# A change to a kernel

A Trainium2 kernel in raw Bass. Each change is traced through the code before it is run; then its result is given, and at the end why.

## The inputs

From the reference program:

~~~python
kernel_name = 'mk_recurrent_d1_jaxref_r4_c70a21'
~~~

The reference program's inputs, by name, type and shape:

~~~text
L0_attn_x: float32 [4, 1024, 256]
L0_attn_W_q: float32 [256, 256]
L0_attn_W_k: float32 [256, 256]
L0_attn_W_v: float32 [256, 256]
L0_attn_W_o: float32 [256, 256]
L0_ffn_wqkv: float32 [2, 256, 1536]
L0_ffn_q_scale: float32 [2, 64]
L0_ffn_k_scale: float32 [2, 64]
L0_ffn_wo: float32 [2, 512, 256]
L0_ffn_ln_g: float32 [2, 256]
L0_ffn_ln_b: float32 [2, 256]
L0_ffn_w1: float32 [2, 256, 1364]
L0_ffn_b1: float32 [2, 1364]
L0_ffn_w2: float32 [2, 682, 256]
L0_ffn_b2: float32 [2, 256]
~~~

## The kernel

This version passes the check below. Parts that the changes do not touch are left out, as marked.

~~~python
import numpy as np
import concourse.bass as bass
from concourse import mybir
from contextlib import ExitStack
F32 = mybir.dt.float32
F32R = mybir.dt.float32r
BF16 = mybir.dt.bfloat16
ALU = mybir.AluOpType
ACT = mybir.ActivationFunctionType
AX = mybir.AxisListType
P = 128
D = 256
KD = D // P
BATCH, SEQ = 4, 1024
TOK = BATCH * SEQ
TILES = TOK // P
TPB = SEQ // P
SUP = 4
SUPERS = TILES // SUP
ST_ROWS = BATCH * (SEQ + 1)
CH, CD = 16, 16
GH = 4
CG = CH // GH
CS = CD ** -0.5
VW = 32
# ... lines 26 to 28 left out
SLOTS = 3
LOADS = 2 * len(PAIRS) + 1
LAYERS = 2
LH, LD = 8, 64
# ... lines 33 to 37 left out
NEG = -1e30
# ... lines 39 to 42 left out
ONE = 1
BIG = 3e38
def stage_row(stage, tile):
    if isinstance(tile, tuple):
# ... lines 47 to 51 left out
def stack_transfers(K, QKP, VA, n, u):
    qs, ks, vin, _, _ = K.stacks
# ... lines 54 to 58 left out
    return out + [(vin[:, u], VA[n // CG, n % CG])]
def phase_project(nc, K, x, X, QKP, VA, wqk, wv):
    FIRST_AT, FIRST_TURNS = 2, 4
    with ExitStack() as c:
        sb = lambda n, s, d: c.enter_context(nc.sbuf_tensor(n, s, d))
        ps = lambda n, s, d: c.enter_context(nc.psum_tensor(n, s, d))
        mine = []
        def sem(name):
            mine.append(c.enter_context(nc.semaphore(name)))
            return mine[-1]
# ... lines 69 to 79 left out
        parts = sb("p1_parts", [P, CG, 3, SUP * P], BF16)
        rest = sb("p1_rest", [P, CG, SUP * P], F32)
        vst = sb("p1_vst", [P, 2, CG, SUP, GH * CD], F32)
# ... lines 83 to 90 left out
        xn_stored, part_stored, v_stored = K.stored
# ... lines 92 to 97 left out
        block = c.enter_context(nc.Block())
        def steps(e, first, step):
            first()
            for s in range(SUPERS):
                step(s, s % 2, s // 2, s == SUPERS - 1)
        @block.sync
        def _(sp):
            sp.dma_start(xin[:, 0], x_t[0]).then_inc(x_loaded[0], 16)
# ... lines 106 to 111 stand in the diff
                sp.dma_start(X[bass.ds(row, SUP * P), :].rearrange("(n p) d -> p n d", p=P),
                             xn[:, j]).then_inc(xn_stored[j], 16)
            def rest_of(s, j, it):
                for g in range(CG):
# ... lines 116 to 121 stand in the diff
                if turn == 0:
                    sp.wait_ge(part_stored[0], ONE + 2 * 16)
                    for i in range(2):
                        sp.wait_ge(v_stored[i], ONE + 16)
# ... lines 126 to 144 stand in the diff
                pool.sem_inc(K.passed, 1)
                pool.tensor_scalar(ve[:, j], mv[:, j, :, 1], 1e-5, None, ALU.add).then_inc(ve_ready, 1)
                pool.wait_ge(ve_ready, ONE + s + 1)
                pool.tensor_tensor(rstd[:, j], ve[:, j], K.mhalf[:, 0:SUP], ALU.pow).then_inc(rstd_ready, 1)
            def step(s, j, it, final):
                for g in range(CG):
# ... lines 151 to 158 stand in the diff
                pool.wait_ge(masked, ONE + 8)
                pool.affine_select(out=K.later[:, 512 - P:512], in_=K.later[:, 512 - P:512], compare_op=ALU.is_ge,
                                   fill=NEG, base=0, pattern=[[-1, P]], channel_multiplier=1).then_inc(masked, 1)
                pool.wait_ge(masked, ONE + 9)
            def window_masks():
# ... lines 164 to 166 left out
                for kind in range(3):
                    own = kind // 2
                    pool.affine_select(out=m[:, kind, own], in_=m[:, kind, own], compare_op=ALU.is_ge, fill=NEG,
                                       base=0, pattern=[[-1, P]], channel_multiplier=1).then_inc(masked, 1)
                    prev = m[:, kind, 1 - own]
                    if kind:
                        pool.affine_select(out=prev, in_=prev, compare_op=ALU.is_ge, fill=NEG,
                                           base=0, pattern=[[1, P]], channel_multiplier=-1).then_inc(masked, 1)
                    else:
                        pool.memset(prev, NEG).then_inc(masked, 1)
            def first():
                rstd_of(0, 0)
                rstd_of(1, 1)
                window_masks()
                causal_presets()
            steps(pool, first, step)
        @block.scalar
        def _(act):
            act.wait_ge(w_loaded, ONE + 32)
            act.activation(whi[:, :, :], wst[:, :, :], ACT.Copy).then_inc(w_hi, 1)
            def hi_of(s, j):
                act.wait_ge(t_ready, ONE + s + 1)
                act.activation(thi[:, j], pT[:, :, :], ACT.Copy).then_inc(t_hi, 1)
            def step(s, j, it, final):
                for g in range(CG):
                    u = s * CG + g
                    act.wait_ge(q_ready, ONE + u + 1)
                    act.wait_ge(part_stored[g], ONE + s * 16)
                    act.activation(parts[:, g, 0], pQ[:, g], ACT.Copy).then_inc(part0, 1)
                    act.wait_ge(rest_ready, ONE + CG + u + 1)
                    act.activation(parts[:, g, 1], rest[:, g], ACT.Copy).then_inc(part1, 1)
                    if g == CG - 2 and not final:
                        hi_of(s + 1, 1 - j)
# ... lines 200 to 206 stand in the diff
                dve.wait_ge(x_loaded[j], ONE + (it + 1) * 16)
                for n in range(SUP):
                    dve.bn_stats(stt[:, j, n], xin[:, j, n]).then_inc(stats, 1)
                dve.wait_ge(stats, ONE + s * SUP + SUP)
                dve.sem_inc(K.passed, 1)
                for n in range(SUP):
                    dve.bn_aggr(mv[:, j, n], stt[:, j, n]).then_inc(mv_ready, 1)
# ... lines 214 to 218 left out
                                            ALU.subtract, ALU.mult)
                ins.then_inc(xn_ready, 1)
            def lo_of(s, j):
                dve.wait_ge(t_hi, ONE + s + 1)
                dve.tensor_tensor(tlo[:, j], pT[:, :, :], thi[:, j].bitcast(F32), ALU.subtract).then_inc(t_lo, 1)
# ... lines 224 to 233 stand in the diff
                        normalise(s + 1, 1 - j, it + j)
                    u = s * CG + g
# ... lines 236 to 241 stand in the diff
                    dve.wait_ge(v_ready, ONE + s * 2 + v + 1)
                    if v == 0:
# ... lines 244 to 255 stand in the diff
                    for n in range(SUP):
                        ins = pe.transpose(pT[:, k, n * P:(n + 1) * P], xn[:, j, n, k * P:(k + 1) * P], K.ident[:, :])
                ins.then_inc(t_ready, 1)
            def first():
                transposes(0, 0)
                pe.wait_ge(w_split, ONE + 1)
            def step(s, j, it, final):
                pe.wait_ge(t_lo, ONE + s + 1)
                for g in range(CG):
                    pe.wait_ge(rest_ready, ONE + s * CG + g + 1)
# ... lines 266 to 270 left out
                    if g == CG - 2 and not final:
# ... lines 272 to 280 left out
                    if o == 1:
                        ins.then_inc(v_ready, 1)
            steps(pe, first, step)
def phase_causal(nc, K, QKP, VA, AO):
    ITERS = BATCH * CG
# ... lines 286 to 294 stand in the diff
    DIAGONAL = [k for k, (half, j) in enumerate(STEPS) if j // (TPB // 2) == half]
    SHIFT_STEP = 9
    OUT_STEP = 5
    LATE_STEP = 1
    SPREAD_AT = 2
    RJ = NJ + 3
    HALF = SEQ // 2
    def plan(started, more):
        at, chunk, index = [], NEARLY, NJ + NEARLY + (not started) - (0 if more else NEARLY)
        for k in range(NSTEP):
            todo = []
            if more == 2:
                todo += [("early", i) for i in range(*EARLY.get(k, (0, 0)))]
            if more:
                for _ in range(PER[k]):
# ... lines 310 to 317 left out
            at.append([(index + i, *t) for i, t in enumerate(todo)])
            index += len(todo)
        return at, index
    def span(k):
        half, j = STEPS[k]
        q0 = max(half * HALF, j * P)
        return q0, (half + 1) * HALF - q0
    with ExitStack() as c:
        sb = lambda n, s, d: c.enter_context(nc.sbuf_tensor(n, s, d))
        ps = lambda n, s, d: c.enter_context(nc.psum_tensor(n, s, d))
        mine = []
        def sem(name):
            mine.append(c.enter_context(nc.semaphore(name)))
            return mine[-1]
        qs, ks, vin, va, loaded = K.stacks
# ... lines 333 to 337 left out
        shift = sb("ca_shift", [2 * GH, SEQ], BF16)
# ... lines 339 to 346 left out
        shifted = [sem(f"ca_shifted{i}") for i in range(SLOTS)]
        ring_full, ring_free = sem("ca_ring_full"), sem("ca_ring_free")
        min_done, hi_done, split_done = sem("ca_min_done"), sem("ca_hi_done"), sem("ca_split_done")
        s_ready, p_ready, pv_done = sem("ca_s_ready"), sem("ca_p_ready"), sem("ca_pv_done")
# ... lines 351 to 353 left out
        ao_t = AO.rearrange("(b f t p) (g c) -> b f g p t c", b=BATCH, f=2, p=P, g=CG)
        block = c.enter_context(nc.Block())
        def run(e, first, step):
            first()
            for n in range(ITERS):
                step(n, n % SLOTS, n // SLOTS, n > 0, min(ITERS - 1 - n, 2))
        @block.gpsimd
        def _(pool):
            for u in range(SLOTS):
# ... lines 363 to 367 left out
            def spread(u, it):
                pool.wait_ge(loaded[u % SLOTS], ONE + (it + 1 + u // SLOTS) * LOADS * 16)
                pool.sem_inc(K.passed, 1)
                pool.tensor_copy(va[:, u % SLOTS].rearrange("p t (h w) -> p t h w", w=VW)[:, :, :, 0:CD],
                                 vin[:, u % SLOTS].rearrange("p t (h d) -> p t h d", d=CD)).then_inc(va_ready, 1)
# ... lines 373 to 375 left out
            def step(n, u, it, started, more):
                for i, k in enumerate(DIAGONAL):
                    if i == SPREAD_AT and more:
                        spread(u + 1, it)
                    for pair in range(2):
                        p = pr[:, k % 2, pair, :, 0:P]
                        pool.wait_ge(p_ready, ONE + 2 + n * 2 * NSTEP + 2 * k + pair + 1)
                        pool.sem_inc(K.passed, 1)
                        pool.affine_select(out=p, in_=p, compare_op=ALU.is_ge, fill=0.0, base=0,
                                           pattern=[[0, 2], [1, P]], channel_multiplier=-1).then_inc(cut, 1)
            run(pool, lambda: None, step)
        @block.sync
        def _(sp):
            def load(n, u):
                xn_stored, part_stored, v_stored = K.stored
                sp.wait_ge(part_stored[n % CG], ONE + (n // CG + 1) * 2 * 16)
                for i in range(2):
                    sp.wait_ge(v_stored[i], ONE + (n // CG + 1) * 16)
                for transfer in stack_transfers(K, QKP, VA, n, u):
                    sp.dma_start(*transfer).then_inc(loaded[u], 16)
# ... lines 396 to 400 left out
            def store(n, half, jobs):
                sp.wait_ge(ring_free, ONE + RING + jobs)
                sp.dma_start(ao_t[n // CG, half, n % CG], att[:, half].rearrange("p t h d -> p t (h d)"))\
                  .then_inc(att_stored[half], 16)
            def first():
                for n in range(1, SLOTS):
                    load(n, n)
# ... lines 408 to 420 stand in the diff
                sp.wait_ge(att_stored[half], ONE + ITERS * 16)
        @block.tensor
        def _(pe):
            def ring(job, n):
                pe.wait_ge(ring_free, ONE + n * RJ + job + 1)
# ... lines 426 to 433 left out
            def load_wait(u, it):
                pe.wait_ge(loaded[u % SLOTS], ONE + (it + 1 + u // SLOTS) * LOADS * 16)
            def turn_shift(n, job):
                pe.wait_ge(split_done, ONE + n + 1)
                view = ring(*job)[0:2 * GH, :].bitcast(BF16)
                for i in range(TPB):
                    ins = pe.transpose(view[:, i * P:(i + 1) * P], nms[:, i].rearrange("p a h -> p (a h)"),
                                       K.identb[:, :])
                ins.then_inc(ring_full, 1)
            def scores(n, u, k, pair):
                half, j = STEPS[k]
                q0, w = span(k)
                pe.wait_ge(p_ready, ONE + n * 2 * NSTEP + 2 * k + pair + 1)
# ... lines 447 to 450 left out
                ins.then_inc(s_ready, 1)
            def weighted(n, u, k):
# ... lines 453 to 455 left out
                pe.wait_ge(p_ready, ONE + 2 + n * 2 * NSTEP + 2 * k + 2)
# ... lines 457 to 468 left out
            def turn_out(n, half, job):
                pe.wait_ge(ot_copied, ONE + n * 2 + half + 1)
                bank = ring(*job)
                for t in range(SUP):
                    ins = pe.transpose(bank[:, t * P:(t + 1) * P], ot[:, half, t * P:(t + 1) * P], K.ident[:, :])
# ... lines 474 to 482 left out
            def step(n, u, it, started, more):
                at, _ = plan(started, more)
                def do(jobs):
                    for job, kind, which in jobs:
                        if kind == "max":
                            maxima(which, n + 1, (u + 1) % SLOTS, (job, n))
                        elif kind == "early":
                            if which == 0:
                                load_wait(u + 2, it)
                            maxima(which, n + 2, (u + 2) % SLOTS, (job, n))
                        elif kind == "shift":
                            turn_shift(n + 1, (job, n))
                        else:
                            turn_out(n - which, which, (job, n))
                if not started:
# ... lines 498 to 512 stand in the diff
        @block.scalar
        def _(act):
            def step(n, u, it, started, more):
                for k in range(NSTEP):
                    q0, w = span(k)
                    for pair in range(2):
                        act.wait_ge(s_ready, ONE + n * 2 * NSTEP + 2 * k + pair + 1)
                        act.wait_ge(pv_done, ONE + n * NSTEP + max(k - 1, 0))
                        act.activation(pr[:, k % 2, pair, :, 0:w], pS[:, pair, :, 0:w], ACT.Exp,
                                       scale=CS).then_inc(p_ready, 1)
                    if k == 0 and started:
                        copy_out(n - 1, 1)
                    if k == TPB // 2:
                        copy_out(n, 0)
            def copy_out(n, half):
                act.wait_ge(pv_done, ONE + n * NSTEP + (TPB // 2, NSTEP)[half])
# ... lines 529 to 531 left out
            copy_out(ITERS - 1, 1)
        @block.vector
        def _(dve):
            start_at_one(dve, mine)
            def take_max(idx, job):
# ... lines 537 to 545 left out
                else:
                    dve.tensor_reduce(mx[:, i, h, ch:ch + 1], pR[jb % RING][:, 0:w], AX.X, ALU.max,
# ... lines 548 to 576 left out
            def step(n, u, it, started, more):
                at, _ = plan(started, more)
                for job, kind, which in sum(at, []):
                    if kind == "early":
                        take_max(which, (job, n))
                    elif kind == "max":
                        take_max(which, (job, n))
                        if which == NJ - 1:
                            split(n + 1, n * RJ + job + 1)
                    elif kind == "shift":
                        dve.wait_ge(shifted[u], ONE + (it + 1) * 2 * 16)
                        take_shift((job, n))
                    else:
                        take_out(n - which, which, (job, n))
            dve.sem_inc(ring_free, RING)
            run(dve, first, step)
            take_out(ITERS - 1, 1, (NJ + 2, ITERS - 1))
def load_h(sp, F, layer, X, s, j):
    r0 = (2 * layer + 1) * ST_ROWS + s * SUP * P + s * SUP // TPB + 1
    for cols, first in ((slice(0, P), r0), (slice(P, D), r0 - 1)):
        sp.dma_start(F.hh[:, j, :, cols], X[bass.ds(first, SUP * P), cols].rearrange("(n p) d -> p n d", p=P))\
# ... lines 598 to 600 left out
def phase_window(nc, K, W, F, layer, X, wqkv, wo, qk_scales, w1):
# ... lines 602 to 605 left out
    base, masks = K.base, K.masks
    S = W.sems
    g0 = layer * NW
    def steps(e, step):
        with e.Fori(0, NW // 4 - 1) as it:
            for j in range(4):
                step(it * 4 + j, j, it)
        for j in range(4):
            step(NW - 4 + j, j, NW // 4 - 1)
    def ahead(w, j, it, n):
        if isinstance(w, int) and w + n >= NW:
# ... lines 617 to 623 left out
    with nc.Block() as block:
        @block.sync
        def _(sp):
            def load(w, j, it):
                r0 = stage_row(2 * layer, w)
                sp.dma_start(xt[:, j], X[bass.ds(r0, P), :]).then_inc(S["x_loaded"][j], 16)
                sp.dma_start(hs[:, j], X[bass.ds(r0 - 1, P), P:D]).then_inc(S["x_loaded"][j], 16)
            load(0, 0, 0)
            load(1, 1, 0)
# ... lines 633 to 636 left out
            for w in range(2, 4):
                load(w, w, 0)
            def start_feed():
# ... lines 640 to 653 left out
                for i in range(2):
                    load_h(sp, F, layer, X, i, i)
            def step(w, j, it):
                if isinstance(w, int) and w == NW - 4:
                    start_feed()
                sp.wait_ge(S["x1_ready"], ONE + 2 + g0 + w + 1)
                sp.dma_start(X[bass.ds(stage_row(2 * layer + 1, w), P), :], x1[:, j % 2])\
                  .then_inc(S["x1_stored"][j % 2], 16)
                nxt = ahead(w, j, it, 4)
                if nxt:
                    load(*nxt)
            steps(sp, step)
# ... lines 666 to 668 left out
        @block.gpsimd
        def _(pool):
# ... lines 671 to 675 left out
            def inverse_norm(w, j, it):
# ... lines 677 to 680 left out
                pool.tensor_tensor(rs[:, j % 2], ssc[:, :], K.mhalf[:, :], ALU.pow).then_inc(S["rs_ready"], 1)
# ... lines 682 to 694 left out
            pool.tensor_tensor(tab[:, :].rearrange("p t f d -> p t (f d)"), base[:, :].rearrange("p t f d -> p t (f d)"),
# ... lines 696 to 703 left out
            def step(w, j, it):
                nxt = ahead(w, j, it, 2)
                if nxt:
                    pool.wait_ge(S["pn_ready"], ONE + 2 * (g0 + w) + 2)
                rope(nxt)
            steps(pool, step)
        @block.scalar
        def _(act):
# ... lines 712 to 790 left out
            steps(act, step)
        @block.vector
        def _(dve):
# ... lines 794 to 808 left out
            def sum_squares(w, j, it):
                dve.wait_ge(S["sq_ready"], ONE + g0 + w + 1)
                dve.wait_ge(S["ssc_ready"], ONE + g0 + w)
                dve.tensor_reduce(ss[:, j % 2], sq[:, :].rearrange("p (h d) -> p h d", d=LD), AX.X, ALU.add)\
# ... lines 813 to 820 left out
            def maxima(w, t, hf):
                dve.wait_ge(S["s_ready"], ONE + 2 * (g0 + w) + hf + 1)
# ... lines 823 to 885 left out
        @block.tensor
        def _(pe):
            def turn_h(w, j, it):
# ... lines 889 to 891 left out
                pe.transpose(pX[:, 3, 0:P], xt[:, j, 0:P], K.ident[:, :])
                pe.transpose(pX[:, 3, P:D], hs[:, j], K.ident[:, :]).then_inc(S["t_ready"], 1)
            def project(w, j, it):
                pe.wait_ge(S["t_lo"], ONE + g0 + w + 1)
                for z in range(3):
# ... lines 897 to 902 left out
                    else:
                        pe.wait_ge(S["qt_copied"], ONE + g0 + w)
                        pe.wait_ge(S["v_copied"], ONE + g0 + w)
                        if isinstance(w, int) and w == 0:
                            pe.wait_ge(S["t_lo"], ONE + g0 + 2)
                    cols = slice(z * INNER, (z + 1) * INNER)
                    if isinstance(w, int) and w == 0:
# ... lines 910 to 915 left out
            def turn_p(w, j, it, ch, bank):
                pe.wait_ge(S["pn_ready"], ONE + 2 * (g0 + w) + ch // 2 + 1)
                for hh in range(2):
                    for s in range(2):
                        o = (2 * hh + s) * P
                        ins = pe.transpose(pX[:, bank, o:o + P], pn[:, 2 * ch + hh, s * P:(s + 1) * P], K.ident[:, :])
# ... lines 922 to 935 left out
            def attend(w, j, it):
                last = min(w + 3, NW) if isinstance(w, int) else w + 3
# ... lines 938 to 957 left out
            def turn_k(w, j, it):
                last = min(w + 2, NW) if isinstance(w, int) else w + 2
                pe.wait_ge(S["qkn_ready"], ONE + g0 + w + 1)
                pe.wait_ge(S["q_copied"], ONE + g0 + last)
                for ch in range(4):
                    ins = pe.transpose(pX[:, 1, ch * P:(ch + 1) * P], qkn[:, INNER + ch * P:INNER + (ch + 1) * P],
                                       K.ident[:, :])
                ins.then_inc(S["kt_ready"], 1)
            def turn_q(w, j, it):
                last = min(w + 2, NW) if isinstance(w, int) else w + 2
# ... lines 968 to 980 left out
            def score(w, j, it, hf):
# ... lines 982 to 992 left out
                ins.then_inc(S["s_ready"], 1)
# ... lines 994 to 1005 left out
            def step(w, j, it):
                a1, a2, a3 = (ahead(w, j, it, n) for n in (1, 2, 3))
                if a2:
                    project(*a2)
                attend(w, j, it)
                if a3:
                    turn_h(*a3)
                if a1:
                    score(*a1, 0)
                    score(*a1, 1)
                output(w, j, it)
            steps(pe, step)
def phase_feed(nc, K, W, F, layer, X, ln_g, ln_b, b1, w2, b2):
# ... lines 1019 to 1026 left out
    def steps(e, step):
        with e.Fori(0, NS // 2 - 2) as it:
            step(it * 2 + 1, 1, it)
            step(it * 2 + 2, 0, it + 1)
        step(NS - 3, 1, NS // 2 - 2)
        step(NS - 2, 0, NS // 2 - 1)
        step(NS - 1, 1, NS // 2 - 1)
        step(NS, 0, NS // 2)
    def within(s, n):
        return None if isinstance(s, int) and s + n >= NS else s + n
# ... lines 1037 to 1039 left out
        half = slice(3 * P * part, (3, WHOLE)[part] * P)
        return w[:, :, 0:TAIL_COL].rearrange("p k (z c) -> p k z c", z=2)[:, :, :, half]
    with nc.Block() as block:
        @block.sync
        def _(sp):
            def load(dst, src, columns=False, sem="w_loaded"):
                sp.dma_start(dst, src, allow_slow_non_contiguous=columns).then_inc(S[sem], 16)
            def row(stage, s):
                return stage * ST_ROWS + s * N + s * SUP // TPB + 1
            load(lng[:, :], ln_g[layer].rearrange("(k p) -> p k", p=P), True, sem="ln_loaded")
            load(lnb[:, :], ln_b[layer].rearrange("(k p) -> p k", p=P), True, sem="ln_loaded")
            load(b2t[:, :], b2[layer][None, :].broadcast_to([P, D]))
            for half, bias in ((0, b1a), (1, b1g)):
                first = half * HID
                load(bias[:, 0:WHOLE], b1[layer][first:first + HA].rearrange("(c p) -> p c", p=P), True)
                load(bias[GATE_ROW:GATE_ROW + TAIL, WHOLE:HC],
# ... lines 1056 to 1058 left out
            load(w2_st[:, 0:WHOLE], w2[layer][0:HA].rearrange("(c p) n -> p c n", p=P))
            for row0 in (0, GATE_ROW):
                load(w2_st[row0:row0 + TAIL, WHOLE], w2[layer][HA:HID])
            def load_x(s, j):
                sp.dma_start(xr[:, j], X[bass.ds(row(2 * layer + 1, s), N), :].rearrange("(n p) d -> p n d", p=P))\
                  .then_inc(S["x_loaded"][j], 16)
            def store(s, j):
                sp.wait_ge(S["x2_ready"], ONE + 2 + SUP * (g0 + s + 1))
                sp.dma_start(X[bass.ds(row(2 * layer + 2, s), N), :].rearrange("(n p) d -> p n d", p=P), x2[:, j])\
# ... lines 1068 to 1071 left out
            load_h(sp, F, layer, X, 2, 0)
            def step(s, j, it):
                if within(s, 2) is not None:
                    sp.wait_ge(S["hn_ready"], ONE + g0 + s + 1)
                    load_h(sp, F, layer, X, s + 2, j)
                store(s - 1, 1 - j)
                if within(s, 1) is not None:
                    sp.wait_ge(S["xb_ready"], ONE + g0 + s)
                    load_x(s + 1, 1 - j)
            steps(sp, step)
# ... lines 1082 to 1084 left out
        @block.gpsimd
        def _(pool):
            pool.memset(w2_st[:, HC - 1], 0.0).then_inc(S["cleared"], 1)
            def rstd_of(s, j):
                pool.wait_ge(S["mv_ready"], ONE + (g0 + s + 1) * SUP)
                pool.sem_inc(K.passed, 1)
                pool.tensor_scalar(ve[:, j], mv[:, j, :, 1], 1e-5, None, ALU.add).then_inc(S["ve_ready"], 1)
                pool.wait_ge(S["ve_ready"], ONE + g0 + s + 1)
                pool.tensor_tensor(rstd[:, j], ve[:, j], K.mhalf[:, 0:SUP], ALU.pow).then_inc(S["rstd_ready"], 1)
# ... lines 1094 to 1103 left out
            rstd_of(0, 0)
            rstd_of(1, 1)
            def body(s, j, it):
                for ch in range(WHOLE):
                    low(s, j, ch)
                    if ch == 1 and within(s, 2) is not None:
                        rstd_of(s + 2, j)
            body(0, 0, 0)
            def step(s, j, it):
                if within(s, 0) is not None:
                    body(s, j, it)
# ... lines 1115 to 1117 left out
            steps(pool, whole)
        @block.scalar
        def _(act):
# ... lines 1121 to 1148 left out
            def step(s, j, it):
                if within(s, 1) is not None:
                    turned(s + 1, 1 - j)
                if within(s, 0) is not None:
                    gelus(s, j)
            steps(act, step)
        @block.vector
        def _(dve):
            def moments(s, j, it):
                dve.wait_ge(S["h_loaded"][j], ONE + (layer * (NS // 2) + it + 1) * 32)
                for n in range(SUP):
                    dve.bn_stats(stt[:, j, n], hh[:, j, n]).then_inc(S["stats"], 1)
                dve.wait_ge(S["stats"], ONE + (g0 + s) * SUP + SUP)
                dve.sem_inc(K.passed, 1)
                for n in range(SUP):
                    dve.bn_aggr(mv[:, j, n], stt[:, j, n]).then_inc(S["mv_ready"], 1)
# ... lines 1165 to 1200 left out
            def body(s, j, it):
                for ch in range(HC):
                    gated(s, j, ch)
                    if within(s, 2) is not None:
                        if ch == 2:
                            moments(s + 2, j, it + 1)
                        elif ch == 3:
                            normalise(s + 2, j, it + 1)
            moments(0, 0, 0)
# ... lines 1210 to 1216 left out
            moments(1, 1, 0)
# ... lines 1218 to 1223 left out
            for ch in range(2, HC):
                gated(0, 0, ch)
                if ch == 2:
                    moments(2, 0, 1)
# ... lines 1228 to 1231 left out
            def step(s, j, it):
                if within(s, 1) is not None:
                    lo_of(s + 1, 1 - j)
                if within(s, 0) is not None:
                    body(s, j, it)
                residual(s - 1, 1 - j, it - 1 + j)
            steps(dve, step)
        @block.tensor
        def _(pe):
            def turn(s, j):
                pe.wait_ge(S["hn_ready"], ONE + g0 + s + 1)
                pe.wait_ge(S["hf_ready"], ONE + KD * (g0 + s))
                for k in range(KD):
                    for n in range(SUP):
                        ins = pe.transpose(pT[:, k, n * P:(n + 1) * P], hn[:, j, n, k * P:(k + 1) * P], K.ident[:, :])
# ... lines 1247 to 1282 left out
            def step(s, j, it):
                if within(s, 1) is not None:
                    turn(s + 1, 1 - j)
                if within(s, 0) is not None:
                    up(s, j)
                down(s - 1, 1 - j)
            steps(pe, step)
def phase_output(nc, K, AO, X, x, wo, out):
    with ExitStack() as c:
        sb = lambda n, s, d: c.enter_context(nc.sbuf_tensor(n, s, d))
        ps = lambda n, s, d: c.enter_context(nc.psum_tensor(n, s, d))
        mine = []
        def sem(name):
            mine.append(c.enter_context(nc.semaphore(name)))
            return mine[-1]
# ... lines 1298 to 1314 left out
        stored = [sem(f"p3_stored{i}") for i in range(2)]
# ... lines 1316 to 1319 left out
        block = c.enter_context(nc.Block())
        def steps(e, step):
            with e.Fori(0, SUPERS // 2 - 1) as it:
                for j in range(2):
                    step(it * 2 + j, j, it, True)
            step(SUPERS - 2, 0, SUPERS // 2 - 1, True)
            step(SUPERS - 1, 1, SUPERS // 2 - 1, False)
        @block.sync
        def _(sp):
            def load_a(s, j):
                sp.dma_start(a[:, j], tiles(AO)[s]).then_inc(a_loaded[j], 16)
            def load_f(s, j):
                r0 = 2 * LAYERS * ST_ROWS + s * SUP * P + s // 2 + 1
                sp.dma_start(f[:, j], X[bass.ds(r0, SUP * P), :].rearrange("(n p) d -> p n d", p=P))\
# ... lines 1334 to 1342 left out
            def step(s, j, it, more):
                ahead = not (isinstance(s, int) and s + 2 >= SUPERS)
                if ahead:
                    sp.wait_ge(t_ready, ONE + s + 1)
                    load_a(s + 2, j)
                    sp.wait_ge(gate_ready, ONE + s + 1)
                    load_f(s + 2, j)
                sp.wait_ge(res_ready, ONE + s + 1)
                sp.dma_start(tiles(out)[s], res[:, j]).then_inc(stored[j], 16)
                if ahead:
                    load_x(s + 2, j)
            steps(sp, step)
            for j in range(2):
                sp.wait_ge(stored[j], ONE + 16 * SUPERS // 2)
        @block.scalar
        def _(act):
            act.wait_ge(w_loaded, ONE + 16)
            act.activation(whi[:, :, :], wst[:, :, :], ACT.Copy).then_inc(w_hi, 1)
            def hi_of(s, j):
                act.wait_ge(t_ready, ONE + s + 1)
                act.activation(thi[:, j], pT[:, :, :], ACT.Copy).then_inc(t_hi, 1)
            hi_of(0, 0)
            def step(s, j, it, more):
                if more:
                    hi_of(s + 1, 1 - j)
                act.wait_ge(f_loaded[j], ONE + (it + 1) * 16)
                act.wait_ge(prod_ready, ONE + 2 * s)
                act.activation(gate[:, j], f[:, j], ACT.Silu).then_inc(gate_ready, 1)
            steps(act, step)
        @block.vector
        def _(dve):
            start_at_one(dve, mine)
# ... lines 1375 to 1381 left out
            def step(s, j, it, more):
                if more:
                    lo_of(s + 1, 1 - j)
                dve.wait_ge(gate_ready, ONE + s + 1)
                for v in range(2):
                    dve.wait_ge(o_ready, ONE + 2 * s + v + 1)
                    dve.tensor_tensor(prod[:, j, 2 * v:2 * v + 2], pO[:, v], gate[:, j, 2 * v:2 * v + 2],
                                      ALU.mult).then_inc(prod_ready, 1)
                dve.wait_ge(prod_ready, ONE + 2 + 2 * s + 2)
                dve.wait_ge(stored[j], ONE + it * 16)
                dve.wait_ge(x_loaded[j], ONE + (it + 1) * 16)
                dve.tensor_tensor(res[:, j], prod[:, j], xi[:, j], ALU.add).then_inc(res_ready, 1)
            steps(dve, step)
        @block.tensor
        def _(pe):
            def turn(s, j, it):
                pe.wait_ge(a_loaded[j], ONE + (it + 1) * 16)
                pe.wait_ge(t_lo, ONE + s)
                for k in range(KD):
                    for n in range(SUP):
                        ins = pe.transpose(pT[:, k, n * P:(n + 1) * P], a[:, j, n, k * P:(k + 1) * P], K.ident[:, :])
# ... lines 1403 to 1405 left out
            def step(s, j, it, more):
                pe.wait_ge(t_lo, ONE + s + 1)
                for n in range(SUP):
                    v, o = n // 2, n % 2
                    if n == 1 and more:
                        turn(s + 1, 1 - j, it + j)
                    if o == 0:
                        pe.wait_ge(prod_ready, ONE + 2 * s + v + 1)
                    ts = slice(n * P, (n + 1) * P)
                    terms = [(t, w, k) for k in range(KD) for t, w in ((thi, whi), (thi, wlo), (tlo, whi))]
                    for i, (t, w, k) in enumerate(terms):
                        ins = pe.matmul(pO[:, v, o], t[:, j, k, ts], w[:, k], start=i == 0, stop=i == len(terms) - 1)
                    if o == 1:
                        ins.then_inc(o_ready, 1)
            steps(pe, step)
def semaphores(c, nc, prefix, names, rings):
    sems = {n: c.enter_context(nc.semaphore(prefix + n)) for n in names}
    sems.update({n: [c.enter_context(nc.semaphore(f"{prefix}{n}{i}")) for i in range(k)] for n, k in rings.items()})
    return sems
def start_at_one(e, sems):
    for s in sems:
        for x in (s if isinstance(s, list) else [s]):
            e.sem_inc(x, ONE)
class Named:
    pass
def window_tensors(nc, c, W):
    sb = lambda n, s, d: c.enter_context(nc.sbuf_tensor("w_" + n, s, d))
    ps = lambda n, s, d: c.enter_context(nc.psum_tensor("w_" + n, s, d))
# ... lines 1434 to 1447 left out
def feed_tensors(nc, c, F):
    sb = lambda n, s, d: c.enter_context(nc.sbuf_tensor("f_" + n, s, d))
    ps = lambda n, s, d: c.enter_context(nc.psum_tensor("f_" + n, s, d))
# ... lines 1451 to 1461 left out
def program(nc, x, wqk, wv, woc, wqkv, wo, qk_scales, ln_g, ln_b, w1, b1, w2, b2, tables, out):
    with ExitStack() as c:
        sb = lambda n, s, d: c.enter_context(nc.sbuf_tensor(n, s, d))
        X = nc.dram_tensor("X", [(2 * LAYERS + 1) * ST_ROWS, D], F32, kind="Internal").ap()
        QKP = nc.dram_tensor("QKP", [BATCH * CG, P, 3, SEQ], BF16, kind="Internal").ap()
        VA = nc.dram_tensor("VA", [BATCH, CG, P, TPB, GH * CD], F32, kind="Internal").ap()
        AO = nc.dram_tensor("AO", [TOK, D], F32, kind="Internal").ap()
        K = Named()
        K.passed = c.enter_context(nc.semaphore("passed"))
        K.ident = sb("ident", [P, P], F32)
        K.identb = sb("identb", [P, P], BF16)
        K.mhalf = sb("mhalf", [P, 2 * LH], F32)
        K.zeros = sb("zeros", [(2 * LAYERS + 1) * BATCH, D], F32)
        K.masks = sb("masks", [P, 3, 2 * P], F32)
        K.base = sb("base", [P, TPB, 4, LD], F32)
        WS = semaphores(c, nc, "w_", (
# ... lines 1478 to 1481 left out
            "tc_ready", "qkn_ready", "s_ready", "wo_ready"), {"qkv_loaded": 3, "x_loaded": 4, "x1_stored": 2})
        FS = semaphores(c, nc, "f_", (
            "w_loaded", "w1_loaded", "ln_loaded", "w_hi", "w_split", "cleared", "x2_ready", "hn_ready", "xb_ready", "mv_ready", "ve_ready",
            "rstd_ready", "act_ready", "a_hi", "a_lo", "tail_lo", "t_ready", "t_hi", "t_lo", "hf_ready", "g_ready",
            "gelu_done", "stats", "o_ready"), {"h_loaded": 2, "x_loaded": 2, "x2_stored": 2})
# ... lines 1487 to 1511 stand in the diff
                        c1.enter_context(nc.sbuf_tensor("ca_vin", [P, SLOTS, TPB, GH * CD], F32)),
                        c1.enter_context(nc.sbuf_tensor("ca_va", [P, SLOTS, TPB, GH * VW], F32)),
                        [c1.enter_context(nc.semaphore(f"ca_loaded{i}")) for i in range(SLOTS)])
            K.later = c1.enter_context(nc.sbuf_tensor("ca_later", [P, 512], F32))
            K.mx = c1.enter_context(nc.sbuf_tensor("ca_mx", [P, TPB, GH, 2], F32))
            K.stored = [[c1.enter_context(nc.semaphore(f"p1_{n}{i}")) for i in range(k)]
                        for n, k in (("xn_stored", 2), ("part_stored", CG), ("v_stored", 2))]
            phase_project(nc, K, x, X, QKP, VA, wqk, wv)
            phase_causal(nc, K, QKP, VA, AO)
        with ExitStack() as c2:
            sb2 = lambda n, s, d: c2.enter_context(nc.sbuf_tensor(n, s, d))
# ... lines 1523 to 1527 left out
            with nc.Fori(0, LAYERS) as layer:
                with ExitStack() as cw:
                    window_tensors(nc, cw, W)
                    phase_window(nc, K, W, F, layer, X, wqkv, wo, qk_scales, w1)
                with ExitStack() as cf:
                    feed_tensors(nc, cf, F)
                    phase_feed(nc, K, W, F, layer, X, ln_g, ln_b, b1, w2, b2)
        phase_output(nc, K, AO, X, x, woc, out)
def rotary_tables():
    f = np.float32
    half = np.arange(0, LD, 2, dtype=f)
    inv = (f(1) / f(10000) ** (half / f(LD))).astype(f)
    t = np.arange(SEQ, dtype=f)
    freqs = t[:, None] * inv[None, :]
    base = ((half + f(0.4 * LD)) / f(1.4 * LD)).astype(f)
    scale = base[None, :] ** ((t - SEQ // 2) / f(P // 2))[:, None]
# ... lines 1544 to 1548 left out
def kernel(**inputs):
# ... lines 1550 to 1552 left out
    wq, wk = (g[f"L0_attn_W_{n}"].T.reshape(D, CG, GH * CD) for n in "qk")
    scales = np.stack([h for n in "qk" for s in [g[f"L0_ffn_{n}_scale"]] for h in (s, np.roll(s, LD // 2, axis=-1))],
                      axis=1)
    arrays = {
# ... lines 1557 to 1562 left out
        "tables": rotary_tables(),
    }
    nc = bacc.Bacc("TRN2", target_bir_lowering=False, num_devices=1)
    args = {n: nc.dram_tensor(n, a.shape, mybir.dt.from_np(a.dtype), kind="ExternalInput").ap()
            for n, a in arrays.items()}
    out = nc.dram_tensor("out", (TOK, D), F32, kind="ExternalOutput").ap()
    program(nc, out=out, **args)
    r = run_bass_kernel_spmd(nc, [arrays], core_ids=[0])
    return r.results[0]["out"].reshape(BATCH, SEQ, D)
~~~

## The check

Each version is built for the chip and then run in the instruction-level simulator with its race detector on. The run must end, and the outputs must be finite and agree with the reference within bounds. A version can fail by a data race, a semaphore race, a deadlock, NaN or inf, wrong values, a read of memory that it has not written, or a refusal by the build. The simulator fills memory that was never written with NaN and refuses most reads of bytes that still belong to an earlier tile.

## Change 1, to the kernel above

~~~diff
--- before.py
+++ after.py
@@ -106,6 +106,9 @@
             sp.dma_start(wst[:, :, 0:512], wqk.rearrange("(k p) n -> p k n", p=P)).then_inc(w_loaded, 16)
             sp.dma_start(wst[:, :, 512:768], wv.rearrange("(k p) n -> p k n", p=P)).then_inc(w_loaded, 16)
             sp.dma_start(xin[:, 1], x_t[1]).then_inc(x_loaded[1], 16)
+            sp.dma_start(K.base[:, :, :, :], K.tables).then_inc(K.zeroed, 16)
+            sp.wait_ge(K.made, ONE + 1)
+            sp.dma_start(X.rearrange("(g r) d -> g r d", r=SEQ + 1)[:, 0, :], K.zeros[:, :]).then_inc(K.zeroed, 16)
             def store_xn(s, j, it):
                 sp.wait_ge(xn_ready, ONE + s + 1)
                 row = s * SUP * P + it + 1
@@ -116,6 +119,8 @@
                     sp.wait_ge(part2, ONE + CG + s * CG + g + 1)
                     sp.dma_start(QKP[it * CG + g, :, :, j * 512:(j + 1) * 512],
                                  parts[:, g]).then_inc(part_stored[g], 16)
+                    if g == 1 and s + 1 < SUPERS:
+                        rows_of(s + 1, 1 - j)
                 sp.wait_ge(v_copied, ONE + 2 + s * 2 + 2)
                 sp.dma_start(va_t[it, j], vst[:, j]).then_inc(v_stored[j], 16)
             def first_group(turn):
@@ -126,19 +131,28 @@
                 share = -(-LOADS // FIRST_TURNS)
                 for transfer in stack_transfers(K, QKP, VA, 0, 0)[turn * share:(turn + 1) * share]:
                     sp.dma_start(*transfer).then_inc(K.stacks[4][0], 16)
-            def step(s, j, it, final):
-                store_xn(s, j, it)
+            def rows_of(s, j):
+                store_xn(s, j, s // 2)
                 if s + 2 < SUPERS:
                     sp.dma_start(xin[:, j], x_t[s + 2]).then_inc(x_loaded[j], 16)
+            def step(s, j, it, final):
                 rest_of(s, j, it)
                 if FIRST_AT <= s < FIRST_AT + FIRST_TURNS:
                     first_group(s - FIRST_AT)
-            steps(sp, lambda: None, step)
+            steps(sp, lambda: rows_of(0, 0), step)
             for j in range(2):
                 sp.wait_ge(xn_stored[j], ONE + 16 * SUPERS // 2)
             sp.wait_ge(K.zeroed, 32)
         @block.gpsimd
         def _(pool):
+            pool.memset(K.zeros[:, :], 0.0).then_inc(K.made, 1)
+            pool.memset(K.ident[:, :], 0.0).then_inc(K.made, 1)
+            pool.memset(K.identb[:, :], 0.0).then_inc(K.made, 1)
+            pool.wait_ge(K.made, ONE + 3)
+            for t in (K.ident, K.identb):
+                pool.affine_select(out=t[:, :], in_=t[:, :], compare_op=ALU.not_equal, fill=1.0,
+                                   base=0, pattern=[[-1, P]], channel_multiplier=1).then_inc(K.made, 1)
+            pool.memset(K.mhalf[:, :], -0.5)
             pool.sem_inc(part2, CG)
             def rstd_of(s, j):
                 pool.wait_ge(mv_ready, ONE + (s + 1) * SUP)
@@ -151,8 +165,8 @@
                     pool.wait_ge(part1, ONE + s * CG + g + 1)
                     pool.tensor_tensor(parts[:, g, 2], rest[:, g], parts[:, g, 1],
                                        ALU.subtract).then_inc(part2, 1)
-                if s + 2 < SUPERS:
-                    rstd_of(s + 2, j)
+                    if g == CG - 2 and s + 2 < SUPERS:
+                        rstd_of(s + 2, j)
             def causal_presets():
                 pool.memset(K.mx[:, :, :, :], BIG)
                 pool.memset(K.later[:, :], 0.0).then_inc(masked, 1)
@@ -200,7 +214,7 @@
             steps(act, lambda: hi_of(0, 0), step)
         @block.vector
         def _(dve):
-            start_at_one(dve, mine + K.stacks[4] + K.stored)
+            start_at_one(dve, mine + K.stacks[4] + K.stored + [K.made])
             dve.sem_inc(rest_ready, CG)
             dve.sem_inc(v_copied, 2)
             def moments(s, j, it):
@@ -224,10 +238,10 @@
             def first():
                 moments(0, 0, 0)
                 normalise(0, 0, 0)
-                moments(1, 1, 0)
                 dve.wait_ge(w_hi, ONE + 1)
                 dve.tensor_tensor(wlo[:, :, :], wst[:, :, :], whi[:, :, :].bitcast(F32), ALU.subtract).then_inc(w_split, 1)
                 lo_of(0, 0)
+                moments(1, 1, 0)
             def step(s, j, it, final):
                 for g in range(CG):
                     if g == 1 and not final:
@@ -236,6 +250,8 @@
                     dve.wait_ge(part0, ONE + u + 1)
                     dve.wait_ge(part2, ONE + u + 1)
                     dve.tensor_tensor(rest[:, g], pQ[:, g], parts[:, g, 0], ALU.subtract).then_inc(rest_ready, 1)
+                    if g == CG - 2 and s + 2 < SUPERS:
+                        moments(s + 2, j, it + 1)
                     if g == CG - 2 and not final:
                         lo_of(s + 1, 1 - j)
                 for v in range(2):
@@ -244,12 +260,12 @@
                         dve.wait_ge(v_stored[j], ONE + it * 16)
                     dve.tensor_copy(vst[:, j, :, 2 * v:2 * v + 2],
                                     pV[:, v].rearrange("p n (g c) -> p g n c", g=CG)).then_inc(v_copied, 1)
-                if s + 2 < SUPERS:
-                    moments(s + 2, j, it + 1)
             steps(dve, first, step)
         @block.tensor
         def _(pe):
             def transposes(s, j):
+                if s == 0:
+                    pe.wait_ge(K.made, ONE + 5)
                 pe.wait_ge(xn_ready, ONE + s + 1)
                 pe.wait_ge(t_lo, ONE + s)
                 for k in range(KD):
@@ -286,9 +302,9 @@
     RING = 3
     MAXJOBS = [(h, i, ch) for i in range(TPB - 1, -1, -1) for h in range(GH) for ch in range(1 + i // 4)]
     NJ = len(MAXJOBS)
-    PER = [6, 5, 4, 4, 5, 5, 5, 5, 2, 0, 0, 0]
-    EARLY = {10: (0, 3), 11: (3, 7)}
-    A, B = 2, 3
+    PER = [6, 3, 6, 3, 6, 4, 5, 3, 3, 0, 0, 0]
+    EARLY = {9: (0, 4), 10: (4, 6), 11: (6, 9)}
+    PLACES = [(2, 3), (2, 6), (2, 3), (0, 1), (2, 4), (0, 3), (2, 3), (1, 7), (3, 8), (3, 3), (5, 5), (2, 6)]
     NEARLY = max(end for _, end in EARLY.values())
     STEPS = [(0, j) for j in range(TPB // 2)] + [(1, j) for j in range(TPB)]
     NSTEP = len(STEPS)
@@ -408,13 +424,14 @@
                 place_shift(0, NJ + NEARLY + 1)
             def step(n, u, it, started, more):
                 at, _ = plan(started, more)
+                if n and n - 1 + SLOTS < ITERS:
+                    sp.wait_ge(s_ready, ONE + n * 2 * NSTEP)
+                    load(n - 1 + SLOTS, (u - 1) % SLOTS)
                 for job, kind, half in sum(at, []):
                     if kind == "out":
                         store(n - half, half, n * RJ + job + 1)
                     elif kind == "shift":
                         place_shift((u + 1) % SLOTS, n * RJ + job + 1)
-                    if kind == "out" and half == 1 and not (isinstance(n, int) and n - 1 + SLOTS >= ITERS):
-                        load(n - 1 + SLOTS, (u - 1) % SLOTS)
             run(sp, first, step)
             store(ITERS - 1, 1, (ITERS - 1) * RJ + NJ + 3)
             for half in range(2):
@@ -498,15 +515,16 @@
                     pe.wait_ge(ones, ONE + SLOTS)
                 pe.wait_ge(shifted[u], ONE + (it + 1) * 2 * 16)
                 for k in range(NSTEP):
+                    first_ones, next_ones = PLACES[k]
                     scores(n, u, k, 0)
-                    do(at[k][:A])
+                    do(at[k][:first_ones])
                     scores(n, u, k, 1)
-                    do(at[k][A:B])
+                    do(at[k][first_ones:next_ones])
                     if k:
                         weighted(n, u, k - 1)
                     elif started:
                         weighted(n - 1, (u - 1) % SLOTS, NSTEP - 1)
-                    do(at[k][B:])
+                    do(at[k][next_ones:])
             run(pe, first, step)
             weighted(ITERS - 1, (ITERS - 1) % SLOTS, NSTEP - 1)
             turn_out(ITERS - 1, 1, (NJ + 2, ITERS - 1))
@@ -1487,25 +1505,9 @@
         K.starts = [(x, ONE) for sems in (WS, FS) for v in sems.values() for x in (v if isinstance(v, list) else [v])]
         K.starts += [(WS["kt_copied"], 1), (WS["exp_done"], 2), (WS["x1_ready"], 2), (WS["ot_lo"], 2),
                      (WS["qt_copied"], 1), (FS["act_ready"], 2), (FS["x2_ready"], 2)]
-        made = c.enter_context(nc.semaphore("made"))
-        K.zeroed = zeroed = c.enter_context(nc.semaphore("zeroed"))
-        with nc.Block() as block:
-            @block.gpsimd
-            def _(pool):
-                pool.memset(K.mhalf[:, :], -0.5)
-                pool.memset(K.zeros[:, :], 0.0).then_inc(made, 1)
-                pool.wait_ge(made, 1)
-                pool.memset(K.ident[:, :], 0.0).then_inc(made, 1)
-                pool.memset(K.identb[:, :], 0.0).then_inc(made, 1)
-                pool.wait_ge(made, 3)
-                for t in (K.ident, K.identb):
-                    pool.affine_select(out=t[:, :], in_=t[:, :], compare_op=ALU.not_equal, fill=1.0,
-                                       base=0, pattern=[[-1, P]], channel_multiplier=1).then_inc(made, 1)
-            @block.sync
-            def _(sp):
-                sp.dma_start(K.base[:, :, :, :], tables).then_inc(zeroed, 16)
-                sp.wait_ge(made, 1)
-                sp.dma_start(X.rearrange("(g r) d -> g r d", r=SEQ + 1)[:, 0, :], K.zeros[:, :]).then_inc(zeroed, 16)
+        K.made = c.enter_context(nc.semaphore("made"))
+        K.zeroed = c.enter_context(nc.semaphore("zeroed"))
+        K.tables = tables
         with ExitStack() as c1:
             K.stacks = (c1.enter_context(nc.sbuf_tensor("ca_qs", [SROWS, SLOTS, GH, SEQ], BF16)),
                         c1.enter_context(nc.sbuf_tensor("ca_ks", [SROWS, SLOTS, GH, SEQ], BF16)),
~~~

### Trace

1. Hunks in order.
 - SP project prologue: adds the `K.base` load, `sp.wait_ge(K.made, ONE + 1)` and the `K.zeros` store to X, on `K.zeroed`.
 - `rest_of`: calls `rows_of(s + 1, 1 - j)` at g == 1. `rows_of` holds `store_xn` and the `xin` reload.
 - Pool prologue: memsets of zeros, ident, identb, two selects, `mhalf`.
 - Pool step: `rstd_of(s + 2)` moves to g == CG - 2.
 - DVE: `K.made` joins `start_at_one`; `moments(1)` follows `lo_of(0)`; `moments(s + 2)` moves to g == CG - 2.
 - PE: waits `K.made` ONE + 5 before the first transposes.
 - Causal: PER, EARLY and PLACES replace the old tables.
 - Causal SP: the load moves to the step's start behind `s_ready`.
 - PE split points come from PLACES.
 - Program: the setup Block goes; `K.made`, `K.zeroed` and `K.tables` are fields.

2. The removed Block carried `pool.wait_ge(made, 1)`, `pool.wait_ge(made, 3)`, `sp.wait_ge(made, 1)` and the barrier at its end. New counts on `K.made`: DVE start 1, three memsets, two selects, total 6. `pool.wait_ge(K.made, ONE + 3)` needs 4, which is exactly start plus three memsets. `pe.wait_ge(K.made, ONE + 5)` needs all 6. Both are unambiguous, so the selects follow their memsets and PE follows both selects.

3. `sp.wait_ge(K.made, ONE + 1)` needs 2. Can it be met without the zeros memset? The increments possible before it include start (DVE), zeros, ident, identb (Pool). Start plus zeros gives 2; zeros plus ident also gives 2 if DVE is late. Start plus ident without zeros would need ident to complete first. The Trainium skill's page "GPSIMD Engine Reference" says each core takes the next instruction only after its own share, and that completion needs all eight cores; ident complete therefore implies zeros complete. The data are safe in every case. Two different sets of increments can still meet the wait, because the Pool increments are not ordered after the DVE start. A strict semaphore check could object. This stays open as a risk and is weighed at the end.

4. Does one engine running past a waiter's value occur in the passing code? ACT issues the `p_ready` increment of pair 1 with no wait on Pool's wait for pair 0, and PE does the same with `s_ready`. Single-engine run-ahead is therefore accepted. The cross-engine start is the only new ingredient in step 3.

5. `K.mhalf` has no increment. Its reader is Pool's `tensor_tensor(... K.mhalf[:, 0:SUP], ALU.pow)`. Between them stand `tensor_scalar(...).then_inc(ve_ready, 1)` and `pool.wait_ge(ve_ready, ONE + s + 1)`. The tensor_scalar sits behind the memset on every core, and each core reads its own partitions, so the wait covers the memset too. Later phases read after the block's end. Apart from Pool's select on it, `K.identb` is first read in the causal phase.

6. `K.zeroed` receives 16 + 16 and `sp.wait_ge(K.zeroed, 32)` needs both. The zero rows are g * 1025. xn stores start at `s * SUP * P + it + 1`: s=0 gives 1..512, s=1 gives 513..1024, s=2 gives 1026. They are disjoint from rows 0, 1025 and so on.

7. SP order in project. First: rows_of(0) waits `xn_ready` 2, stores, then loads x_t[2] into xin[0]. Step 0: after part stores g=0 and 1, rows_of(1) waits `xn_ready` 3. DVE calls `normalise(s + 1, ...)` when g reaches 1, before the rest of g=1, whose part2 SP has already waited for. No cycle. Step 3: rows_of(4) loads x_t[6] into xin[0] after normalise(4). Step 7: no rows_of. Final `xn_stored[j]` is 1 + 64 = ONE + 16 * 8 // 2, so the counts close.

8. DVE and Pool. `moments(s + 2, j, it + 1)` at step 0, g=2 waits `x_loaded[0]` 33; x_t[2] was issued in SP's first(). At step 5, moments(7) waits `x_loaded[1]` 65 and x_t[7] was issued by rows_of(5) in step 4. The mv and rstd halves of j: normalise(s) ran in step s-1 on DVE, after `rstd_ready` from Pool's read of mv; DVE's wait for `stats` stands before the overwrite of mv and Pool's wait for `mv_ready` before that of rstd, so both overwrites are ordered. Pool's rstd_of(s+2) at g=2 waits `mv_ready`; DVE reaches moments after only `rest_ready` of g=2, which does not need that rstd. In first(), normalise(0) needs rstd_of(0), which needs moments(0) alone; lo_of(0) needs PE and ACT, neither of which needs moments(1).

9. Causal counts. NJ = 4 * (4*1 + 4*2) = 48. PER now sums 6+3+6+3+6+4+5+3+3 = 39, and NEARLY = 9; 39 + 9 = 48. EARLY covers 0..8 without a gap. Index base for n=0 is 48+9+1 = 58; its 50 jobs end at 108 = RJ 51 + 57. For n=14 the base is 57 and 42 jobs end at 99 = 51 + 48. For n=15 the base is 48, its two output jobs end at 50, and the tail job is NJ + 2 = 50. Consistent.

10. Lines 310 to 317 are left out, so the order of shift and out jobs inside a list is unseen. PE, SP and DVE all flatten the same `plan`, and PE's slices are [:a], [a:b], [b:], with a <= b in all twelve pairs. No job is lost or reordered. The late output is at step 1 by `LATE_STEP`, and `weighted(n - 1, ...)` runs in k=0, before it. OUT_STEP 5 follows weighted(n, 3) at k=4. No slice puts an output ahead of its producer.

11. Early jobs 0..3 for n+2 now run at k=9. All 48 maxima of n+1 end by k=8, where DVE calls `split(n + 1, ...)`. The early takes then write `mx` on DVE behind the split. The split body is left out; its reads of mx cannot be checked here.

12. Moved load. Step 1 loads group 3 into slot 0 after `s_ready` 1 + 24, all scores of group 0. Readers of slot 0: scores(0) done; maxima(0) earlier on PE. Is vin[0] already spread? weighted(0, k) for diagonal steps needs Pool's `cut`, by the kernel's design, and Pool's spread precedes those cuts; the exact waiting lines, among 457 to 468, are left out. The last score of group 0 lies behind the weighted calls of steps 0 to 9. va is not the target of the load. The n-1 weighted tail reads va, so it is untouched.

13. Deadlock test: step 1's `load_wait(u + 2, it)` at k=9 waits for group 3; SP issued it at its step 1 start, needing only scores of step 0. Loads run for n = 1..13, giving groups 3..15; early jobs run for n = 0..13, needing groups 2..15. SP finishes step n-1's stores and shift before that wait. After its start on DVE, `s_ready` rises on PE alone. No cycle.

14. Weighing. No data race, deadlock, lost job or unwritten read follows from the printed lines. The riskiest access is SP's read of `K.zeros` behind `sp.wait_ge(K.made, ONE + 1)`; Pool's in-order completion makes every way of meeting it include the zeros memset. The remaining danger is a semaphore complaint about that same wait, since start and ident are interchangeable there. The forecast is a pass, with a semaphore race as the main alternative.

Verdict before the run: it passes the check (chance of passing: 60 in 100).

### Result

The version failed with a semaphore race.

~~~text
SemaphoreRace: SP (I-58) waits for semaphore $179 made >= 2, which can be met by Pool (I-182) (incremented it to 1), Pool (I-183) (incremented it to 2) and also by Pool (I-182) (incremented it to 1), Pool (I-183) (incremented it to 2), Pool (I-184) (incremented it to 3), DVE (I-537) (incremented it to 4), Pool (I-186) (incremented it to 5): on hardware the wait may pass after either.
~~~

## Trying a fix

Step 3 found this race. `made >= 2` is SP's `ONE + 1`; Pool I-182 and I-183 are the zeros and ident memsets, and DVE I-537 is the start, which is unordered with them. A Pool wait after the zeros memset must hold ident back until both intended increments have landed.

~~~diff
--- before.py
+++ after.py
@@ -147,4 +147,5 @@
         def _(pool):
             pool.memset(K.zeros[:, :], 0.0).then_inc(K.made, 1)
+            pool.wait_ge(K.made, ONE + 1)
             pool.memset(K.ident[:, :], 0.0).then_inc(K.made, 1)
             pool.memset(K.identb[:, :], 0.0).then_inc(K.made, 1)
~~~

Only the DVE start and the zeros memset can now bring `made` to 2; every later increment follows Pool's wait for both. The counts for `ONE + 3` and `ONE + 5` stay exact, and the start depends on nothing, so no cycle arises. What remains is a fault that the first one hid, in the unsignalled `K.mhalf` memset, the moved causal load or the early maxima behind left-out lines; the ordering found for them makes a pass likelier. Chance of passing: 85 in 100.

The patched version passed the check.

The run confirms that the added `pool.wait_ge(K.made, ONE + 1)` ends the race; the patched version was not run on a chip. The patch removes the reported race and keeps change 1 whole. It gives up Pool's freedom to start ident before DVE's start lands. "Must hold ident back" is too strong: with `[K.made]` out of the start list, raw counts 1, 3 and 5 would leave Pool the only source. No run tested the other hunks alone.

## Why change 1 failed

The message reports a breach of this rule: a wait may not be meetable by different sets of equal increments unless the increments that it leaves out are ordered after it, or after those that it counted. Before the change, `made` had Pool increments only, and `pool.wait_ge(made, 1)` stood between the zeros and ident memsets.

On a chip this wait looks harmless (not run). Every way to 2 contains a Pool increment, DVE giving only 1. The Trainium skill's "GPSIMD Engine Reference" has each core finish its share before the next instruction and has completion need all eight cores, so ident's increment implies zeros is written. Only the checker objects.

The trace in hindsight. Step 3 reached the right place: "Two different sets of increments can still meet the wait, because the Pool increments are not ordered after the DVE start." It left this as something that "could" be objected to. Step 14 then let the safety of the data in `K.zeros` outweigh it and forecast a pass, although the check lists a semaphore race as a failure of its own and the step itself named "a semaphore race as the main alternative".

Step 4's "The cross-engine start is the only new ingredient in step 3" is false: in the passing code `s_ready` and `p_ready` come from `sem`, so they are in `mine` and get their start from DVE too. What is new with `made` is that nothing orders Pool's first increments against that start while SP waits for only some of them. The printed code sufficed. Step 2 listed the removed `pool.wait_ge(made, 1)` but did not ask what it had held apart.

Step 5's argument for `K.mhalf` was not contradicted: the patched version passes with that memset still uncounted. The counts of step 2 hold on recount.

To carry over. When a semaphore gets increments from more than one engine, a start increment included, check each wait for different increment sets that reach it. Where the increments are equal, if one that a set leaves out is ordered neither after the wait nor after the increments that the set counts, this check fails the version even where every set leaves the data safe.
